# A change to a kernel

A Trainium2 kernel in raw Bass. Each change is traced through the code before it is run; then its result is given, and at the end why.

## The inputs

From the reference program:

~~~python
kernel_name = 'mk_adaln_d1_jaxref_r8_5775f3'
_drawn_inputs = setup_inputs
def setup_inputs(seed: int=0):
    np.random.seed(seed)
    _w = jnp.asarray
    def _L0_attn_setup():
        import jax, jax.numpy as jnp
        import numpy as np
        DT = 1.0
        N_HEAD = 16
        key = jax.random.key(seed)
        ks = jax.random.split(key, 10)
        B, T, D = (2, 256, 128)
        s = 1.0 / np.sqrt(D)
        return {'x': jax.random.normal(ks[0], (B, T, D), dtype=jnp.float32), 'Wq': jax.random.uniform(ks[1], (D, D), jnp.float32, -s, s), 'bq': jnp.zeros((D,), jnp.float32), 'Wk': jax.random.uniform(ks[2], (D, D), jnp.float32, -s, s), 'bk': jnp.zeros((D,), jnp.float32), 'Wv': jax.random.uniform(ks[3], (D, D), jnp.float32, -s, s), 'bv': jnp.zeros((D,), jnp.float32), 'Wo': jax.random.uniform(ks[4], (D, D), jnp.float32, -s, s), 'bo': jnp.zeros((D,), jnp.float32), 'alpha': jnp.float32(0.01)}
    _L0_attn_in = _L0_attn_setup()
    def _L0_ffn_setup():
        import jax, jax.numpy as jnp
        import numpy as np
        B, S, D = (2, 256, 128)
        E, K, F = (16, 2, 64)
        FS = 128
        key = jax.random.key(seed)
        ks = jax.random.split(key, 8)
        def w(k, shape, fan_in):
            return jax.random.normal(k, shape, jnp.float32) / np.sqrt(fan_in).astype(np.float32)
        return {'x': jax.random.normal(ks[0], (B, S, D), jnp.float32), 'Wr': w(ks[1], (D, E), D), 'Wg': w(ks[2], (E, D, F), D), 'Wu': w(ks[3], (E, D, F), D), 'Wd': w(ks[4], (E, F, D), F), 'Sg': w(ks[5], (D, FS), D), 'Su': w(ks[6], (D, FS), D), 'Sd': w(ks[7], (FS, D), FS)}
    _L0_ffn_in = _L0_ffn_setup()
    _L0_c = _w((lambda *s: np.random.randn(*s).astype(np.float32) * 0.05)(8, 128))
    _L0_wmod = _w((lambda *s: np.random.randn(*s).astype(np.float32) * 0.05)(128, 6 * 128) * 128 ** (-0.5))
    _d = {'L0_attn_x': _L0_attn_in['x'], 'L0_attn_Wq': _L0_attn_in['Wq'], 'L0_attn_bq': _L0_attn_in['bq'], 'L0_attn_Wk': _L0_attn_in['Wk'], 'L0_attn_bk': _L0_attn_in['bk'], 'L0_attn_Wv': _L0_attn_in['Wv'], 'L0_attn_bv': _L0_attn_in['bv'], 'L0_attn_Wo': _L0_attn_in['Wo'], 'L0_attn_bo': _L0_attn_in['bo'], 'L0_attn_alpha': _L0_attn_in['alpha'], 'L0_ffn_Wr': _L0_ffn_in['Wr'], 'L0_ffn_Wg': _L0_ffn_in['Wg'], 'L0_ffn_Wu': _L0_ffn_in['Wu'], 'L0_ffn_Wd': _L0_ffn_in['Wd'], 'L0_ffn_Sg': _L0_ffn_in['Sg'], 'L0_ffn_Su': _L0_ffn_in['Su'], 'L0_ffn_Sd': _L0_ffn_in['Sd'], 'L0_c': _L0_c, 'L0_wmod': _L0_wmod}
    _x0 = _d['L0_attn_x']
    _d['L0_attn_x'] = jax.random.normal(jax.random.fold_in(jax.random.key(seed), 1), (8, 256, 128), dtype=_x0.dtype)
    del _x0
    return _d
def setup_inputs(seed=0):
    import zlib
    import numpy as np
    out = dict(_drawn_inputs(seed))
    spreads = {'L0_attn_bq': (0.0, 0.8),
     'L0_attn_bk': (0.0, 0.8),
     'L0_attn_bv': (0.0, 0.564),
     'L0_attn_bo': (0.0, 0.313)}
    factors = {'L0_attn_Wq': 8.0,
     'L0_attn_Wk': 8.0,
     'L0_attn_Wv': 8.0,
     'L0_attn_Wo': 3.802,
     'L0_ffn_Wr': 3.323,
     'L0_ffn_Wg': 3.324,
     'L0_ffn_Wu': 3.144,
     'L0_ffn_Wd': 3.139}
    for name, (base, spread) in spreads.items():
        noise = np.random.default_rng([zlib.crc32(name.encode()), seed]).standard_normal(out[name].shape)
        drawn = base * np.exp(spread * noise) if base else spread * noise
        out[name] = jnp.asarray(drawn.astype(out[name].dtype))
    for name, factor in factors.items():
        out[name] = (out[name] * factor).astype(out[name].dtype)
    return out
~~~

## The kernel

This version passes the check below. Parts that the changes do not touch are left out, as marked.

~~~python
from contextlib import ExitStack
import numpy as np
import concourse.bass as bass
from concourse import mybir
F32 = mybir.dt.float32
F32R = mybir.dt.float32r
BF16 = mybir.dt.bfloat16
ALU = mybir.AluOpType
ACT = mybir.ActivationFunctionType
AX_X = mybir.AxisListType.X
P = 128
NB, SEQ, D = 8, 256, 128
HEADS, HD = 16, 8
E, FE, FS = 16, 64, 128
EPS = 1e-5
CHUNK = 512
NCHUNK = NB * SEQ // CHUNK
TT = CHUNK // P
BPC = CHUNK // SEQ
QUAD = 4
NG = HEADS // QUAD
STEPS = BPC * HEADS
QUADS = STEPS // QUAD
SLOTS = 4
VW, VD = 32, 9
NU = E * FE // P + FS // P
ROUTED = NU - 1
STACK = SLOTS * 16
PAIR = QUAD // 2
RING = 2 * QUAD
SB = QUAD
FR = 3
GU = 4
LAG_D = 3
NEG = -3.0e38
HUGE = 3.0e38
Q_HI, Q_LO, K_LO, K_HI = range(4)
SLOT_BLOCKS = ((Q_HI, K_HI), (Q_HI, K_LO), (Q_LO, K_HI), (Q_LO, K_LO))
SPLITS = ((), (), (0,), (1, 2), (3,), (4, 5), (6,), (7, 8))
W_Q, W_K, W_V, W_O = range(4)
B_Q, B_K, B_V, B_O = range(4)
SA, CA1, SB_, CB1, GA, GB = range(6)
def build(nc, x, c_t, w_attn, vecs, alpha, w_r, w_gu, w_d, w_mod, lag, ident, out):
    x_v = x.rearrange("(n p) d -> p n d", p=P)
    out_v = out.rearrange("(n p) d -> p n d", p=P)
    cw_dram = nc.dram_tensor("cw_dram", [NCHUNK, E, CHUNK], F32)
    with ExitStack() as ctx:
        def sb(name, shape, dt=F32):
            return ctx.enter_context(nc.sbuf_tensor(name, shape, dt))
        def sem(name):
            return ctx.enter_context(nc.semaphore(name))
# ... lines 52 to 54 left out
        wa_sb = sb("wa_sb", [P, 4, D])
        vec_sb = sb("vec_sb", [P, 4])
        wr_sb = sb("wr_sb", [P, E])
        wgu_sb = sb("wgu_sb", [P, NU, 2, P])
        wgu_hi = sb("wgu_hi", [P, NU, 2, P], F32R)
        wgu_lo = sb("wgu_lo", [P, NU, 2, P], F32R)
        wd_sb = sb("wd_sb", [P, NU, D])
        wd_hi = sb("wd_hi", [P, NU, D], F32R)
        wd_lo = sb("wd_lo", [P, NU, D], F32R)
        wmod_sb = sb("wmod_sb", [P, 6, D])
        ct_sb, silu_c = sb("ct_sb", [P, NB]), sb("silu_c", [P, NB])
        mod_t = sb("mod_t", [P, 6, NB])
        gate_s, gate_m = sb("gate_s", [P, 2, NB]), sb("gate_m", [P, 2, NB])
        bo2, ga_bo = sb("bo2", [P, 1]), sb("ga_bo", [P, NB])
        nhalf = sb("nhalf", [P, TT])
        x_all = sb("x_all", [P, NCHUNK * TT, D])
        stats, mv, var_e, rstd = (sb("stats", [P, TT, 6]), sb("mv", [P, TT, 2]),
                                  sb("var_e", [P, TT]), sb("rstd", [P, TT]))
        stats2, mv2, var_e2, rstd2 = (sb("stats2", [P, TT, 6]), sb("mv2", [P, TT, 2]),
                                      sb("var_e2", [P, TT]), sb("rstd2", [P, TT]))
        xn, xn2 = sb("xn", [P, TT, D]), sb("xn2", [P, TT, D])
        nmean, nmr = sb("nmean", [P, TT]), sb("nmr", [P, TT])
        nmean2, nmr2 = sb("nmean2", [P, TT]), sb("nmr2", [P, TT])
# ... lines 78 to 80 left out
        qk = sb("qk", [P, 4, CHUNK], F32R)
        qk_st = sb("qk_st", [P, 2, NG, CHUNK], F32R)
# ... lines 83 to 102 left out
        bank = [ctx.enter_context(nc.psum_tensor(f"bank{i}", [P, CHUNK], F32)) for i in range(8)]
        ps_s, ps_t, ps_o, ps_m = bank[0:SB], bank[SB:SB + 2], bank[6], bank[7]
        ps_gu, ps_y, ps_x = bank[0:GU], bank[GU:GU + 2], bank[6]
        s = {n: sem(n) for n in (
            "ld_x0 ld_x ld_mod ld_attn ld_decay ld_ffn nalpha_ok decay_raw decay_ok silu_ok modt_mm modt_ok "
            "bo_mm bo_ok gate_a gate_b gate_c gate_ok gabo_ok vone_ok pool_init lg_init whi_ok wlo_ok "
            "stats_ok mv_ok vare_ok rstd_ok nmean_ok nmr_ok xn_ok lnt_done h_ok qk_mm qk_hi_ok qk_lo_ok v_mm v_ok "
            "s_done ttr_done nd_done t_done exp_done pv_done ot_ok c_done rs_ok norm_ok "
# ... lines 111 to 115 left out
        s_st = [sem(f"stacked{g}") for g in range(NG)]
        s_cwb = [sem(f"cwb_in{u}") for u in range(ROUTED)]
        s_out = sem("out_written")
        block = ctx.enter_context(nc.Block())
        def of_chunk(ap, c):
            return ap[:, c, :]
        def xs_of(c):
            return x_all[:, c * TT:c * TT + TT, :]
        def seq_cols(b):
            return slice(b * SEQ, b * SEQ + SEQ)
        @block.sync
        def _(sp):
            sp.dma_start(x_all[:, 0:TT, :], x_v[:, 0:TT, :]).then_inc(s["ld_x0"], 16)
            for ap, dram in ((ct_sb[:], c_t), (wmod_sb[:], w_mod)):
                sp.dma_start(ap, dram).then_inc(s["ld_mod"], 16)
            for ap, dram in ((id_f[:], ident), (wa_sb[:], w_attn), (vec_sb[:], vecs)):
                sp.dma_start(ap, dram).then_inc(s["ld_attn"], 16)
            for ap, dram in ((decay[:], lag), (alpha_sb[:], alpha.to_broadcast([P, 1]))):
                sp.dma_start(ap, dram).then_inc(s["ld_decay"], 16)
            sp.dma_start(x_all[:, TT:, :], x_v[:, TT:, :]).then_inc(s["ld_x"], 16)
            for ap, dram in ((wr_sb[:], w_r), (wgu_sb[:], w_gu), (wd_sb[:], w_d)):
                sp.dma_start(ap, dram).then_inc(s["ld_ffn"], 16)
            def stack(c, g):
                if g == 0 or c == 0:
                    sp.wait_ge(s["qk_lo_ok"], c * 2 + 2)
                if c:
                    sp.wait_ge(s["s_done"], (c - 1) * STEPS + 8 * g + 8)
                for slot, (bq, bk) in enumerate(SLOT_BLOCKS):
                    sp.dma_start(qk_st[slot:P:SLOTS, :, g, :].bitcast(F32),
                                 qk[32 * g:32 * g + 32, bq:bk + 1:bk - bq, :].bitcast(F32)).then_inc(s_st[g], 16)
            def weights_out(c):
                sp.wait_ge(s["cwt_ok"], c + 1)
                sp.dma_start(cw_dram[c], cw_t[:]).then_inc(s["cw_out"], 16)
            def weights_in(c, u):
                if c:
                    sp.wait_ge(s["mul_done"], (c - 1) * ROUTED + u + 1)
                for k in range(2):
                    e = 2 * u + k
                    sp.dma_start(cwb[k * FE:k * FE + FE, u, :],
                                 cw_dram[c, e:e + 1, :].to_broadcast([FE, CHUNK])).then_inc(s_cwb[u], 16)
            for c in range(NCHUNK):
                for g in range(NG):
                    stack(c, g)
            weights_out(0)
            sp.wait_ge(s["cw_out"], 16)
            for u in range(ROUTED):
                weights_in(0, u)
            weights_out(1)
            for c in range(NCHUNK):
                for u in range(ROUTED):
                    if c + 1 < NCHUNK:
                        if u == 0:
                            sp.wait_ge(s["cw_out"], 16 * (c + 2))
                        weights_in(c + 1, u)
                    if u == 5 and c:
                        sp.wait_ge(s["y_added"], c)
                        sp.dma_start(out_v[:, (c - 1) * TT:c * TT, :], xs_of(c - 1)).then_inc(s_out, 16)
                if c + 2 < NCHUNK:
                    weights_out(c + 2)
            c = NCHUNK - 1
            sp.wait_ge(s["y_added"], c + 1)
            sp.dma_start(out_v[:, c * TT:c * TT + TT, :], xs_of(c)).then_inc(s_out, 16)
            sp.wait_ge(s_out, 16 * NCHUNK)
        @block.gpsimd
        def _(pool):
            nc.gpsimd.memset(nhalf[:], -0.5).then_inc(s["pool_init"], 1)
            nc.gpsimd.memset(lg[:], NEG).then_inc(s["lg_init"], 1)
            def rstd_of(c, mv_, var_, rstd_, ready, mid, done):
                pool.wait_ge(s[ready], c + 1)
                nc.gpsimd.tensor_scalar(var_[:], mv_[:, :, 1], 1.0, EPS, ALU.mult, ALU.add).then_inc(s[mid], 1)
                pool.wait_ge(s[mid], c + 1)
                nc.gpsimd.tensor_tensor(rstd_[:], var_[:], nhalf[:], ALU.pow).then_inc(s[done], 1)
            def shift_of(c, mv_, nmean_, rstd_, nmr_, ready, mid, done):
                nc.gpsimd.tensor_scalar(nmean_[:], mv_[:, :, 0], -1.0, None, ALU.mult).then_inc(s[mid], 1)
                pool.wait_ge(s[ready], c + 1)
                pool.wait_ge(s[mid], c + 1)
                nc.gpsimd.tensor_tensor(nmr_[:], nmean_[:], rstd_[:], ALU.mult).then_inc(s[done], 1)
            def ln1(c):
                rstd_of(c, mv, var_e, rstd, "mv_ok", "vare_ok", "rstd_ok")
                shift_of(c, mv, nmean, rstd, nmr, "rstd_ok", "nmean_ok", "nmr_ok")
            def ln2(c):
                rstd_of(c, mv2, var_e2, rstd2, "mv2_ok", "vare2_ok", "rstd2_ok")
                shift_of(c, mv2, nmean2, rstd2, nmr2, "rstd2_ok", "nmean2_ok", "nmr2_ok")
            def negdiff(i, q):
                for n in range(QUAD * q, QUAD * q + QUAD):
                    pool.wait_ge(s["ttr_done"], i * STEPS + n + 1)
                    for t in range(BPC):
                        last = nc.gpsimd.tensor_scalar(sc[:, n % RING, t, :], sc[:, n % RING, t, :], -1.0,
                                                       mx[:, n % RING, t:t + 1], ALU.mult, ALU.add)
                    last.then_inc(s["nd_done"], 1)
            def chunk(i):
                for q in range(QUADS):
                    negdiff(i, q)
                    if q == 0 and i < NCHUNK - 1:
                        ln1(i + 1)
                    if q == (4 if i == NCHUNK - 1 else 6) and i:
                        ln2(i - 1)
            pool.wait_ge(s["pool_init"], 1)
            ln1(0)
            nc.gpsimd.memset(v_one[:], 0.0).then_inc(s["pool_init"], 1)
            pool.wait_ge(s["pool_init"], 2)
            for k in range(2):
                cells = v_one[:, k, 0:TT * HEADS * VW].rearrange("p (a w) -> p a w", w=VW)
                nc.gpsimd.memset(cells[:, :, VD + HD:VD + HD + 1], 1.0).then_inc(s["vone_ok"], 1)
            for i in range(NCHUNK):
                chunk(i)
            for i in range(NCHUNK):
                for u in range(NU):
                    pool.wait_ge(s["ahi_ok"], i * NU + u + 1)
                    nc.gpsimd.tensor_tensor(act_lo[:, u % FR, :], act[:, u % FR, :],
                                            act_hi[:, u % FR, :].bitcast(F32), ALU.subtract).then_inc(s["alo_ok"], 1)
                    if i == 0 and u == 6:
                        ln2(NCHUNK - 1)
        @block.scalar
        def _(act_e):
            def affine(dst, src, at, scale, bias):
                return nc.scalar.activation(dst, src, ACT.Identity, bias=bias[:, at:at + 1],
                                            scale=scale[:, at:at + 1])
            def h1(c):
                act_e.wait_ge(s["lnt_done"], c + 1)
                for b in range(BPC):
                    last = affine(h_t[:, seq_cols(b)], ps_m[:, seq_cols(b)], c * BPC + b,
                                  mod_t[:, CA1, :], mod_t[:, SA, :])
                last.then_inc(s["h_ok"], 1)
            def xn_of(c, rstd_, nmr_, dst, ready, done, tiles=range(TT)):
                act_e.wait_ge(s[ready], c + 1)
                for t in tiles:
                    last = nc.scalar.activation(dst[:, t, :], x_all[:, c * TT + t, :], ACT.Identity,
                                                bias=nmr_[:, t:t + 1], scale=rstd_[:, t:t + 1])
                if tiles[-1] == TT - 1:
                    last.then_inc(s[done], 1)
            def qk_hi_of(c, i, ps):
                act_e.wait_ge(s["qk_mm"], c * 2 + i + 1)
                if c and i == 0:
                    act_e.wait_ge(s_st[NG - 1], c * STACK)
                nc.scalar.activation(qk[:, (Q_HI, K_HI)[i], :], ps[:], ACT.Identity,
                                     bias=vec_sb[:, (B_Q, B_K)[i]:(B_Q, B_K)[i] + 1],
                                     scale=1.0).then_inc(s["qk_hi_ok"], 1)
            def v_take(c, ps):
                act_e.wait_ge(s["v_mm"], c + 1)
                if c > 1:
                    act_e.wait_ge(s["pv_done"], (c - 1) * QUADS)
                cells = v_one[:, c % 2, 0:TT * HEADS * VW].rearrange("p (a w) -> p a w", w=VW)
                nc.scalar.activation(cells[:, :, VD:VD + HD], ps[:].rearrange("p (a d) -> p a d", d=HD),
                                     ACT.Copy).then_inc(s["v_ok"], 1)
# ... lines 261 to 275 left out
            def gated(c):
                act_e.wait_ge(s["wo_done"], c + 1)
                for b in range(BPC):
                    last = affine(res_t[:, seq_cols(b)], ps_m[:, seq_cols(b)], c * BPC + b, mod_t[:, GA, :], ga_bo)
                last.then_inc(s["rt_ok"], 1)
            def h2(c, parts=(0, 1)):
                act_e.wait_ge(s["ln2t_done"], c + 1)
                for k in parts:
                    dst, done = ((h2_t[:], "h2t_ok"), (of_chunk(h2_hi, c), "h2hi_ok"))[k]
                    for b in range(BPC):
                        last = affine(dst[:, seq_cols(b)], ps_m[:, seq_cols(b)], c * BPC + b,
                                      mod_t[:, CB1, :], mod_t[:, SB_, :])
                    last.then_inc(s[done], 1)
            def router_exp(c):
                act_e.wait_ge(s["ls_ok"], c + 1)
                nc.scalar.activation(ex[:], ex[:], ACT.Exp).then_inc(s["ex_ok"], 1)
            def weights_take(c):
                act_e.wait_ge(s["cwt_done"], c + 1)
                if c:
                    act_e.wait_ge(s["cw_out"], 16 * c)
                nc.scalar.activation(cw_t[:], ps_m[0:E, :], ACT.Copy).then_inc(s["cwt_ok"], 1)
            def split(k):
                if k == 0:
                    act_e.wait_ge(s["ld_ffn"], 48)
                nc.scalar.activation(wgu_hi[:, k, :, :], wgu_sb[:, k, :, :], ACT.Copy)
                nc.scalar.activation(wd_hi[:, k, :], wd_sb[:, k, :], ACT.Copy).then_inc(s["whi_ok"], 1)
# ... lines 302 to 307 left out
            def late(i, q):
                prev, nxt = i > 0, i < NCHUNK - 1
                if q == 0 and i > 1:
                    h2(i - 2)
                if q == 1 and prev:
                    out_t(i - 1, 1)
                if q == 2 and nxt:
                    h1(i + 1)
                if q == 3 and nxt:
                    qk_hi_of(i + 1, 0, ps_m)
                if q == 2 and not nxt:
                    attn_take(i - 1)
                if q == 6 and not nxt:
                    h2(i - 1)
                if q == 4 and prev and nxt:
                    gated(i - 1)
                if q == 5:
                    out_t(i, 0)
                if q == 6 and nxt:
                    v_take(i + 1, ps_m)
                if q == (7 if nxt else 5) and i > 1:
                    weights_take(i - 2)
            def chunk(i):
                prev, nxt = i > 0, i < NCHUNK - 1
                for q in range(QUADS):
                    early(i, q)
                    if q:
                        exps(i, q - 1, 0)
                    elif prev:
                        exps(i - 1, QUADS - 1, 0)
                    late(i, q)
                    if q:
                        exps(i, q - 1, 1)
                    elif prev:
                        exps(i - 1, QUADS - 1, 1)
                    if q == (7 if nxt else 5) and prev:
                        xn_of(i - 1, rstd2, nmr2, xn2, "nmr2_ok", "xn2_ok")
                    if q == 1 and nxt:
                        xn_of(i + 1, rstd, nmr, xn, "nmr_ok", "xn_ok")
                    if q == 3 and i > 1:
                        router_exp(i - 2)
                    if not prev:
                        for k in SPLITS[q]:
                            split(k)
            act_e.wait_ge(s["ld_mod"], 32)
            nc.scalar.activation(silu_c[:], ct_sb[:], ACT.Silu).then_inc(s["silu_ok"], 1)
            act_e.wait_ge(s["ld_decay"], 32)
            act_e.wait_ge(s["nalpha_ok"], 1)
            nc.scalar.activation(decay[:], decay[:], ACT.Exp, scale=nalpha[:, 0:1]).then_inc(s["decay_raw"], 1)
            act_e.wait_ge(s["modt_ok"], 2)
            h1(0)
            qk_hi_of(0, 0, ps_m)
            qk_hi_of(0, 1, ps_t[0])
            act_e.wait_ge(s["vone_ok"], 2)
            v_take(0, ps_t[1])
            act_e.wait_ge(s["gabo_ok"], 1)
            for i in range(NCHUNK):
                chunk(i)
# ... lines 366 to 368 left out
            def upper(i, u):
                act_e.wait_ge(s["act_ok"], i * NU + u + 1)
                if i or u >= FR:
                    act_e.wait_ge(s["down_done"], i * NU + u + 1 - FR)
                nc.scalar.activation(act_hi[:, u % FR, :], act[:, u % FR, :], ACT.Copy).then_inc(s["ahi_ok"], 1)
            def y_gated(c):
                act_e.wait_ge(s["down_done"], c * NU + NU)
                for b in range(BPC):
                    at = c * BPC + b
                    last = nc.scalar.activation(y_t[:, seq_cols(b)], ps_y[c % 2][:, seq_cols(b)], ACT.Identity,
                                                scale=mod_t[:, GB, at:at + 1])
                last.then_inc(s["yt_ok"], 1)
            c = NCHUNK - 1
            for i in range(NCHUNK):
                for u in range(NU):
# ... lines 384 to 386 left out
                    if u < ROUTED:
                        nc.scalar.activation(gate[:], gate[:], ACT.Silu).then_inc(s["silu_done"], 1)
                    else:
                        if n > 1:
                            act_e.wait_ge(s["act_ok"], n - 1)
                        nc.scalar.activation(gate_u[:, n % 2, :], gate[:], ACT.Silu).then_inc(s["silu_done"], 1)
                    if u:
                        upper(i, u - 1)
# ... lines 395 to 398 left out
                    if i == 0:
# ... lines 400 to 404 left out
                            gated(c)
                        if u == 5:
                            weights_take(c - 1)
                        if u >= 7:
                            xn_of(c, rstd2, nmr2, xn2, "nmr2_ok", "xn2_ok", ((0, 1), (2, 3))[u - 7])
                    if i == 1:
                        if u in (1, 2):
                            h2(c, (u - 1,))
                        if u == 8:
                            router_exp(c)
                    if i == 2 and u == 2:
                        weights_take(c)
            upper(c, NU - 1)
            y_gated(c)
        @block.vector
        def _(dve):
            def ln_stats(c, st, sem_st):
                for t in range(TT):
                    last = nc.vector.bn_stats(st[:, t, :], x_all[:, c * TT + t, :])
                last.then_inc(s[sem_st], 1)
            def ln_mean(c, st, mv_, sem_st, sem_mv):
                dve.wait_ge(s[sem_st], c + 1)
                for t in range(TT):
                    last = nc.vector.bn_aggr(mv_[:, t, :], st[:, t, :])
                last.then_inc(s[sem_mv], 1)
            def ln_apply0():
                dve.wait_ge(s["rstd_ok"], 1)
                for t in range(TT):
                    last = nc.vector.tensor_scalar(xn[:, t, :], x_all[:, t, :], mv[:, t, 0:1], rstd[:, t:t + 1],
                                                   ALU.subtract, ALU.mult)
                last.then_inc(s["xn_ok"], 1)
            def qk_lo_of(c, i, ps):
                dve.wait_ge(s["qk_hi_ok"], c * 2 + i + 1)
                bias = vec_sb[:, (B_Q, B_K)[i]:(B_Q, B_K)[i] + 1]
                nc.vector.scalar_tensor_tensor(qk[:, (Q_LO, K_LO)[i], :], ps[:], bias,
                                               qk[:, (Q_HI, K_HI)[i], :].bitcast(F32), ALU.add,
                                               ALU.subtract).then_inc(s["qk_lo_ok"], 1)
# ... lines 442 to 457 left out
            def h2_lo_of(c):
                dve.wait_ge(s["h2hi_ok"], c + 1)
                nc.vector.tensor_tensor(of_chunk(h2_lo, c), h2_t[:], of_chunk(h2_hi, c).bitcast(F32),
                                        ALU.subtract).then_inc(s["h2lo_ok"], 1)
# ... lines 462 to 497 left out
            def head(i, n):
                dve.wait_ge(s["s_done"], i * STEPS + n + 1)
                if i or n >= RING:
                    dve.wait_ge(s["t_done"], i * STEPS + n - RING + 1)
                for t in range(BPC):
                    last = nc.vector.tensor_tensor_reduce(
                        sc[:, n % RING, t, :], ps_s[n % SB][:, t * SEQ:t * SEQ + SEQ], decay[:, t, :],
                        1.0, NEG, ALU.mult, ALU.max, mx[:, n % RING, t:t + 1])
                last.then_inc(s["ttr_done"], 1)
            def route_a(c):
                r_take(c)
                r_top(c)
            def route_b(c):
                r_shift(c)
                r_fill(c)
                r_strike(c)
            def route_c(c):
                r_sum(c)
                r_inverse(c)
                r_keep(c)
                r_weight(c)
            def split(k):
                dve.wait_ge(s["whi_ok"], k + 1)
                nc.vector.tensor_tensor(wgu_lo[:, k, :, :], wgu_sb[:, k, :, :],
                                        wgu_hi[:, k, :, :].bitcast(F32), ALU.subtract)
                nc.vector.tensor_tensor(wd_lo[:, k, :], wd_sb[:, k, :], wd_hi[:, k, :].bitcast(F32),
                                        ALU.subtract).then_inc(s["wlo_ok"], 1)
# ... lines 525 to 533 left out
            def late(i, q):
                prev, nxt = i > 0, i < NCHUNK - 1
                if q == 0 and nxt:
                    if not prev:
                        dve.wait_ge(s["ld_x"], 16)
                    ln_stats(i + 1, stats, "stats_ok")
                    ln_mean(i + 1, stats, mv, "stats_ok", "mv_ok")
                if q == 5 and nxt:
                    qk_lo_of(i + 1, 1, ps_m)
                if q == (6 if nxt else 4) and prev:
                    ln_stats(i - 1, stats2, "stats2_ok")
                    ln_mean(i - 1, stats2, mv2, "stats2_ok", "mv2_ok")
                if q == 7 and not nxt:
                    h2_lo_of(i - 1)
                    route_a(i - 1)
                    route_b(i - 1)
                if i > 1:
                    if q == 1:
                        route_a(i - 2)
                        h2_lo_of(i - 2)
                    if q == 2:
                        route_b(i - 2)
                    if q == (4 if nxt else 3):
                        route_c(i - 2)
            def chunk(i):
                for q in range(QUADS):
                    head(i, QUAD * q)
                    early(i, q)
                    for n in range(QUAD * q + 1, QUAD * q + QUAD):
                        head(i, n)
                    late(i, q)
                    if i == 0:
                        for k in SPLITS[q]:
                            split(k)
            dve.wait_ge(s["ld_x0"], 16)
            ln_stats(0, stats, "stats_ok")
            ln_mean(0, stats, mv, "stats_ok", "mv_ok")
            dve.wait_ge(s["ld_decay"], 32)
            nc.vector.tensor_scalar(nalpha[:], alpha_sb[:], -1.0, None, ALU.mult).then_inc(s["nalpha_ok"], 1)
            dve.wait_ge(s["modt_mm"], 1)
            nc.vector.tensor_copy(mod_t[:, SA:SB_ + 1:SB_ - SA, :],
                                  ps_s[0][:, 0:2 * NB].rearrange("p (m b) -> p m b", m=2)).then_inc(s["modt_ok"], 1)
            nc.vector.tensor_scalar(mod_t[:, CA1:CB1 + 1:CB1 - CA1, :],
                                    ps_s[0][:, 2 * NB:4 * NB].rearrange("p (m b) -> p m b", m=2),
                                    1.0, None, ALU.add).then_inc(s["modt_ok"], 1)
            ln_apply0()
            gate = mod_t[:, GA:GB + 1, :]
            nc.vector.tensor_copy(gate, ps_s[0][:, 4 * NB:6 * NB].rearrange("p (m b) -> p m b", m=2)).then_inc(s["gate_a"], 1)
            dve.wait_ge(s["gate_a"], 1)
            nc.vector.tensor_scalar(gate_s[:], gate, 0.0, 2.0, ALU.is_ge, ALU.mult).then_inc(s["gate_b"], 1)
            dve.wait_ge(s["gate_b"], 1)
            nc.vector.tensor_scalar(gate_s[:], gate_s[:], -1.0, None, ALU.add).then_inc(s["gate_b"], 1)
            dve.wait_ge(s["gate_b"], 2)
            nc.vector.tensor_tensor(gate_m[:], gate, gate_s[:], ALU.mult).then_inc(s["gate_c"], 1)
            dve.wait_ge(s["gate_c"], 1)
            nc.vector.scalar_tensor_tensor(gate, gate_m[:], 0.25, gate_s[:], ALU.max, ALU.mult).then_inc(s["gate_ok"], 1)
            dve.wait_ge(s["decay_raw"], 1)
            nc.vector.tensor_scalar(decay[:], decay[:], float(HD) ** -0.5, None, ALU.mult).then_inc(s["decay_ok"], 1)
            qk_lo_of(0, 0, ps_m)
            qk_lo_of(0, 1, ps_t[0])
            dve.wait_ge(s["bo_mm"], 1)
            nc.vector.tensor_tensor(bo2[:], ps_s[1][:, 0:1], vec_sb[:, B_O:B_O + 1], ALU.add).then_inc(s["bo_ok"], 1)
            dve.wait_ge(s["bo_ok"], 1)
            dve.wait_ge(s["gate_ok"], 1)
            nc.vector.tensor_scalar(ga_bo[:], mod_t[:, GA, :], bo2[:, 0:1], None, ALU.mult).then_inc(s["gabo_ok"], 1)
            dve.wait_ge(s["lg_init"], 1)
            dve.wait_ge(s["decay_ok"], 1)
            for i in range(NCHUNK):
                chunk(i)
            def y_add(c):
                dve.wait_ge(s["yx_done"], c + 1)
                nc.vector.tensor_tensor(xs_of(c), xs_of(c), ps_x[:].rearrange("p (t d) -> p t d", t=TT),
                                        ALU.add).then_inc(s["y_added"], 1)
            c = NCHUNK - 1
            for i in range(NCHUNK):
                for u in range(NU):
# ... lines 610 to 620 left out
                    nc.vector.tensor_tensor(act[:, r, :], gate_u[:, n % 2, :], (gate if u < ROUTED else up)[:],
                                            ALU.mult).then_inc(s["act_ok"], 1)
                    if i and u == 5:
                        y_add(i - 1)
# ... lines 625 to 632 left out
                            ln_stats(c, stats2, "stats2_ok")
                            ln_mean(c, stats2, mv2, "stats2_ok", "mv2_ok")
                    if i == 1:
                        if u == 3:
                            h2_lo_of(c)
                        if u == 5:
                            route_a(c)
                        if u == 6:
                            route_b(c)
                    if i == 2 and u == 0:
                        route_c(c)
            y_add(c)
        @block.tensor
        def _(pe):
            def mm(o, l, r, start=True, stop=True, check=True, transpose=False):
                return nc.tensor.matmul(o, l, r, start=start, stop=stop, skip_group_check=not check,
                                        is_transpose=transpose or None)
            def transpose4(dst, src):
                for t in range(TT):
                    last = mm(dst[:, t * P:t * P + P], src[:, t, :], id_f[:], transpose=True)
                return last
            def tiles(ap):
                return ap[:].rearrange("p (t k) -> p t k", t=TT)
            def lnt(c):
                pe.wait_ge(s["xn_ok"], c + 1)
                transpose4(ps_m, xn).then_inc(s["lnt_done"], 1)
            def project(c, i, ps):
                pe.wait_ge(s["h_ok"], c + 1)
                mm(ps[:], wa_sb[:, (W_Q, W_K)[i], :], h_t[:]).then_inc(s["qk_mm"], 1)
            def project_v(c, ps):
                pe.wait_ge(s["h_ok"], c + 1)
                for t in range(TT):
                    last = mm(ps[:, t * P:t * P + P], h_t[:, t * P:t * P + P], wa_sb[:, W_V, :])
                last.then_inc(s["v_mm"], 1)
# ... lines 667 to 679 left out
            def turn(i, q, half):
                for n in range(QUAD * q + PAIR * half, QUAD * q + PAIR * half + PAIR):
                    pe.wait_ge(s["nd_done"], i * STEPS + n + 1)
                    if i or n >= 2:
                        pe.wait_ge(s["exp_done"], i * STEPS + n - 1)
                    for kt in range(BPC):
                        for qt in range(BPC):
                            at = kt * SEQ + qt * P
                            last = mm(ps_t[n % 2][:, at:at + P], sc[:, n % RING, qt, kt * P:kt * P + P], id_f[:],
                                      transpose=True)
                    last.then_inc(s["t_done"], 1)
# ... lines 691 to 716 left out
            def ln2t(c):
                pe.wait_ge(s["xn2_ok"], c + 1)
                transpose4(ps_m, xn2).then_inc(s["ln2t_done"], 1)
            def router(c):
                pe.wait_ge(s["h2t_ok"], c + 1)
                pe.wait_ge(s["h2hi_ok"], c + 1)
                for t in range(TT):
                    last = mm(ps_m[:, t * E:t * E + E], h2_t[:, t * P:t * P + P], wr_sb[:])
                last.then_inc(s["r_done"], 1)
            def weights_turn(c):
                pe.wait_ge(s["cw_ok"], c + 1)
                for t in range(TT):
                    last = mm(ps_m[0:E, t * P:t * P + P], cw[:, t, :], id_f[:], transpose=True)
                last.then_inc(s["cwt_done"], 1)
# ... lines 731 to 760 left out
            def late(i, q):
                nxt = i < NCHUNK - 1
                if q == 0 and i > 1:
                    if i > 2:
                        pe.wait_ge(s["cwt_ok"], i - 2)
                    else:
                        pe.wait_ge(s["norm_ok"], 2 * i - 1)
                    ln2t(i - 2)
                if q == 1 and i > 1:
                    router(i - 2)
                if q == 2 and nxt:
                    if i:
                        pe.wait_ge(s["norm_ok"], 2 * i)
                    else:
                        pe.wait_ge(s["qk_lo_ok"], 2)
                    lnt(i + 1)
                if q == 3 and nxt:
                    if i:
                        pe.wait_ge(s["at_ok"], i)
                    project(i + 1, 0, ps_m)
                if not nxt:
                    if q == 2:
                        attn_turn(i - 1)
                    if q == 3:
                        res_turn(i - 1)
                    if q == 5:
                        pe.wait_ge(s["x2_ok"], i)
                        weights_turn(i - 2)
                    if q == 6:
                        pe.wait_ge(s["norm_ok"], 2 * i + 1)
                        ln2t(i - 1)
                    if q == 7:
                        router(i - 1)
                if q == 4 and i and nxt:
                    pe.wait_ge(s["qk_lo_ok"], 2 * i + 3)
                    project_o(i - 1)
                if q == 6 and nxt:
                    if i:
                        pe.wait_ge(s["x2_ok"], i)
                    else:
                        pe.wait_ge(s["qk_lo_ok"], 4)
                    project_v(i + 1, ps_m)
                if q == 7 and i > 1 and nxt:
                    pe.wait_ge(s["norm_ok"], 2 * i + 1)
                    weights_turn(i - 2)
            def chunk(i):
                for q in range(QUADS):
                    scores(i, q)
                    early(i, q)
                    if q:
                        turn(i, q - 1, 0)
                    elif i:
                        turn(i - 1, QUADS - 1, 0)
                    if q > 1:
                        values(i, q - 2)
                    elif i:
                        values(i - 1, QUADS - 2 + q)
                    late(i, q)
                    if q:
                        turn(i, q - 1, 1)
                    elif i:
                        turn(i - 1, QUADS - 1, 1)
            pe.wait_ge(s["ld_mod"], 32)
            pe.wait_ge(s["silu_ok"], 1)
            for k, m in enumerate((0, 3, 1, 4, 2, 5)):
                last = mm(ps_s[0][:, k * NB:k * NB + NB], wmod_sb[:, m, :], silu_c[:])
            last.then_inc(s["modt_mm"], 1)
            pe.wait_ge(s["ld_attn"], 48)
            mm(ps_s[1][:, 0:1], wa_sb[:, W_O, :], vec_sb[:, B_V:B_V + 1]).then_inc(s["bo_mm"], 1)
            lnt(0)
            project(0, 0, ps_m)
            project(0, 1, ps_t[0])
            project_v(0, ps_t[1])
            pe.wait_ge(s["gabo_ok"], 1)
            pe.wait_ge(s["v_ok"], 1)
            for i in range(NCHUNK):
                chunk(i)
# ... lines 838 to 840 left out
            pe.wait_ge(s["wlo_ok"], NU)
            def part(i, u, half, done):
                dst, hi, lo = ps_gu[(2 * (i * NU + u) + half) % GU], of_chunk(h2_hi, i), of_chunk(h2_lo, i)
                mm(dst[:], wgu_hi[:, u, half, :], hi, stop=False)
                mm(dst[:], wgu_lo[:, u, half, :], hi, start=False, stop=False)
                mm(dst[:], wgu_hi[:, u, half, :], lo, start=False).then_inc(s[done], 1)
            def down(i, u):
                pe.wait_ge(s["alo_ok"], i * NU + u + 1)
# ... lines 849 to 860 left out
            for i in range(NCHUNK):
                if i:
                    pe.wait_ge(s["h2lo_ok"], i + 1)
                for u in range(NU):
# ... lines 865 to 888 left out
                            pe.wait_ge(s["x2_ok"], c + 1)
                            weights_turn(c - 1)
                    if i == 1:
                        if u == 1:
                            pe.wait_ge(s["cwt_ok"], c)
                            ln2t(c)
                        if u == 4:
                            router(c)
                    if i == 2 and u == 2:
                        pe.wait_ge(s["lg_ok"], c + 1)
                        weights_turn(c)
            for u in range(NU - LAG_D, NU):
                down(c, u)
            y_turn(c)
_OUT = ("out_0_dram", (NB * SEQ, D))
def kernel(**inputs):
# ... lines 905 to 911 left out
    w_gu = np.stack([by_unit(a["Wg"], a["Sg"]), by_unit(a["Wu"], a["Su"])], axis=2)
    w_d = np.concatenate([a["Wd"].reshape(E // 2, P, D), a["Sd"].reshape(1, P, D)]).transpose(1, 0, 2)
    def by_slot(w):
        return w.reshape(NG, QUAD, HD, *w.shape[1:]).swapaxes(0, 1).reshape(w.shape)
# ... lines 916 to 927 left out
    args = [nc.dram_tensor(k, v.shape, mybir.dt.from_np(v.dtype), kind="ExternalInput").ap()
            for k, v in arrays.items()]
    args.append(nc.dram_tensor(_OUT[0], _OUT[1], F32, kind="ExternalOutput").ap())
# ... lines 931 to 934 left out
~~~

## The check

Each version is built for the chip and then run in the instruction-level simulator with its race detector on. The run must end, and the outputs must be finite and agree with the reference within bounds. A version can fail by a data race, a semaphore race, a deadlock, NaN or inf, wrong values, a read of memory that it has not written, or a refusal by the build. The simulator fills memory that was never written with NaN and refuses most reads of bytes that still belong to an earlier tile.

## Change 1, to the kernel above

~~~diff
--- before.py
+++ after.py
@@ -36,10 +36,11 @@
 HUGE = 3.0e38
 Q_HI, Q_LO, K_LO, K_HI = range(4)
 SLOT_BLOCKS = ((Q_HI, K_HI), (Q_HI, K_LO), (Q_LO, K_HI), (Q_LO, K_LO))
-SPLITS = ((), (), (0,), (1, 2), (3,), (4, 5), (6,), (7, 8))
+SPLITS = ((), (0,), (1,), (2, 3), (4,), (5, 6), (7, 8), ())
 W_Q, W_K, W_V, W_O = range(4)
 B_Q, B_K, B_V, B_O = range(4)
 SA, CA1, SB_, CB1, GA, GB = range(6)
+GA_IN, SB_IN, CB_IN, GB_IN = range(2, 6)
 def build(nc, x, c_t, w_attn, vecs, alpha, w_r, w_gu, w_d, w_mod, lag, ident, out):
     x_v = x.rearrange("(n p) d -> p n d", p=P)
     out_v = out.rearrange("(n p) d -> p n d", p=P)
@@ -104,7 +105,7 @@
         ps_s, ps_t, ps_o, ps_m = bank[0:SB], bank[SB:SB + 2], bank[6], bank[7]
         ps_gu, ps_y, ps_x = bank[0:GU], bank[GU:GU + 2], bank[6]
         s = {n: sem(n) for n in (
-            "ld_x0 ld_x ld_mod ld_attn ld_decay ld_ffn nalpha_ok decay_raw decay_ok silu_ok modt_mm modt_ok "
+            "ld_x0 ld_x ld_mod ld_mod_b ld_attn ld_decay ld_ffn nalpha_ok decay_raw decay_ok silu_ok modt_mm modt_ok modb_mm modb_ok "
             "bo_mm bo_ok gate_a gate_b gate_c gate_ok gabo_ok vone_ok pool_init lg_init whi_ok wlo_ok "
             "stats_ok mv_ok vare_ok rstd_ok nmean_ok nmr_ok xn_ok lnt_done h_ok qk_mm qk_hi_ok qk_lo_ok v_mm v_ok "
             "s_done ttr_done nd_done t_done exp_done pv_done ot_ok c_done rs_ok norm_ok "
@@ -121,28 +122,38 @@
             return ap[:, c, :]
         def xs_of(c):
             return x_all[:, c * TT:c * TT + TT, :]
+        def stack_slot(eng, g, slot):
+            bq, bk = SLOT_BLOCKS[slot]
+            eng.dma_start(qk_st[slot:P:SLOTS, :, g, :].bitcast(F32),
+                          qk[32 * g:32 * g + 32, bq:bk + 1:bk - bq, :].bitcast(F32)).then_inc(s_st[g], 16)
         def seq_cols(b):
             return slice(b * SEQ, b * SEQ + SEQ)
         @block.sync
         def _(sp):
             sp.dma_start(x_all[:, 0:TT, :], x_v[:, 0:TT, :]).then_inc(s["ld_x0"], 16)
-            for ap, dram in ((ct_sb[:], c_t), (wmod_sb[:], w_mod)):
+            for ap, dram in ((ct_sb[:], c_t), (wmod_sb[:, SA:CA1 + 1, :], w_mod[:, SA:CA1 + 1, :])):
                 sp.dma_start(ap, dram).then_inc(s["ld_mod"], 16)
+            sp.dma_start(wmod_sb[:, GA_IN:, :], w_mod[:, GA_IN:, :]).then_inc(s["ld_mod_b"], 16)
             for ap, dram in ((id_f[:], ident), (wa_sb[:], w_attn), (vec_sb[:], vecs)):
                 sp.dma_start(ap, dram).then_inc(s["ld_attn"], 16)
             for ap, dram in ((decay[:], lag), (alpha_sb[:], alpha.to_broadcast([P, 1]))):
                 sp.dma_start(ap, dram).then_inc(s["ld_decay"], 16)
             sp.dma_start(x_all[:, TT:, :], x_v[:, TT:, :]).then_inc(s["ld_x"], 16)
-            for ap, dram in ((wr_sb[:], w_r), (wgu_sb[:], w_gu), (wd_sb[:], w_d)):
-                sp.dma_start(ap, dram).then_inc(s["ld_ffn"], 16)
+            def load_ffn():
+                for ap, dram in ((wr_sb[:], w_r), (wgu_sb[:], w_gu), (wd_sb[:], w_d)):
+                    sp.dma_start(ap, dram).then_inc(s["ld_ffn"], 16)
             def stack(c, g):
-                if g == 0 or c == 0:
+                if g == 0 and c:
                     sp.wait_ge(s["qk_lo_ok"], c * 2 + 2)
                 if c:
                     sp.wait_ge(s["s_done"], (c - 1) * STEPS + 8 * g + 8)
-                for slot, (bq, bk) in enumerate(SLOT_BLOCKS):
-                    sp.dma_start(qk_st[slot:P:SLOTS, :, g, :].bitcast(F32),
-                                 qk[32 * g:32 * g + 32, bq:bk + 1:bk - bq, :].bitcast(F32)).then_inc(s_st[g], 16)
+                for slot in range(SLOTS):
+                    stack_slot(sp, g, slot)
+            def stack_first():
+                sp.wait_ge(s["qk_hi_ok"], 2)
+                stack_slot(sp, 0, 0)
+                sp.wait_ge(s["qk_lo_ok"], 2)
+                stack_slot(sp, 0, 1)
             def weights_out(c):
                 sp.wait_ge(s["cwt_ok"], c + 1)
                 sp.dma_start(cw_dram[c], cw_t[:]).then_inc(s["cw_out"], 16)
@@ -155,7 +166,12 @@
                                  cw_dram[c, e:e + 1, :].to_broadcast([FE, CHUNK])).then_inc(s_cwb[u], 16)
             for c in range(NCHUNK):
                 for g in range(NG):
-                    stack(c, g)
+                    if c == 0 and g == 0:
+                        stack_first()
+                    else:
+                        stack(c, g)
+                    if c == 0 and g == 1:
+                        load_ffn()
             weights_out(0)
             sp.wait_ge(s["cw_out"], 16)
             for u in range(ROUTED):
@@ -194,7 +210,11 @@
                 rstd_of(c, mv, var_e, rstd, "mv_ok", "vare_ok", "rstd_ok")
                 shift_of(c, mv, nmean, rstd, nmr, "rstd_ok", "nmean_ok", "nmr_ok")
             def ln2(c):
+                ln2_root(c)
+                ln2_shift(c)
+            def ln2_root(c):
                 rstd_of(c, mv2, var_e2, rstd2, "mv2_ok", "vare2_ok", "rstd2_ok")
+            def ln2_shift(c):
                 shift_of(c, mv2, nmean2, rstd2, nmr2, "rstd2_ok", "nmean2_ok", "nmr2_ok")
             def negdiff(i, q):
                 for n in range(QUAD * q, QUAD * q + QUAD):
@@ -211,12 +231,12 @@
                     if q == (4 if i == NCHUNK - 1 else 6) and i:
                         ln2(i - 1)
             pool.wait_ge(s["pool_init"], 1)
-            ln1(0)
             nc.gpsimd.memset(v_one[:], 0.0).then_inc(s["pool_init"], 1)
             pool.wait_ge(s["pool_init"], 2)
             for k in range(2):
                 cells = v_one[:, k, 0:TT * HEADS * VW].rearrange("p (a w) -> p a w", w=VW)
                 nc.gpsimd.memset(cells[:, :, VD + HD:VD + HD + 1], 1.0).then_inc(s["vone_ok"], 1)
+            ln1(0)
             for i in range(NCHUNK):
                 chunk(i)
             for i in range(NCHUNK):
@@ -225,7 +245,9 @@
                     nc.gpsimd.tensor_tensor(act_lo[:, u % FR, :], act[:, u % FR, :],
                                             act_hi[:, u % FR, :].bitcast(F32), ALU.subtract).then_inc(s["alo_ok"], 1)
                     if i == 0 and u == 6:
-                        ln2(NCHUNK - 1)
+                        ln2_root(NCHUNK - 1)
+                    if i == 0 and u == 7:
+                        ln2_shift(NCHUNK - 1)
         @block.scalar
         def _(act_e):
             def affine(dst, src, at, scale, bias):
@@ -351,13 +373,18 @@
                             split(k)
             act_e.wait_ge(s["ld_mod"], 32)
             nc.scalar.activation(silu_c[:], ct_sb[:], ACT.Silu).then_inc(s["silu_ok"], 1)
+            act_e.wait_ge(s["modt_ok"], 2)
+            h1(0)
             act_e.wait_ge(s["ld_decay"], 32)
             act_e.wait_ge(s["nalpha_ok"], 1)
             nc.scalar.activation(decay[:], decay[:], ACT.Exp, scale=nalpha[:, 0:1]).then_inc(s["decay_raw"], 1)
-            act_e.wait_ge(s["modt_ok"], 2)
-            h1(0)
             qk_hi_of(0, 0, ps_m)
             qk_hi_of(0, 1, ps_t[0])
+            act_e.wait_ge(s["qk_hi_ok"], 2)
+            act_e.wait_ge(s["qk_lo_ok"], 1)
+            stack_slot(act_e, 0, 2)
+            act_e.wait_ge(s["qk_lo_ok"], 2)
+            stack_slot(act_e, 0, 3)
             act_e.wait_ge(s["vone_ok"], 2)
             v_take(0, ps_t[1])
             act_e.wait_ge(s["gabo_ok"], 1)
@@ -405,15 +432,16 @@
                             gated(c)
                         if u == 5:
                             weights_take(c - 1)
-                        if u >= 7:
-                            xn_of(c, rstd2, nmr2, xn2, "nmr2_ok", "xn2_ok", ((0, 1), (2, 3))[u - 7])
                     if i == 1:
-                        if u in (1, 2):
-                            h2(c, (u - 1,))
-                        if u == 8:
+                        if u < 2:
+                            xn_of(c, rstd2, nmr2, xn2, "nmr2_ok", "xn2_ok", ((0, 1), (2, 3))[u])
+                        if u in (4, 5):
+                            h2(c, (u - 4,))
+                    if i == 2:
+                        if u == 1:
                             router_exp(c)
-                    if i == 2 and u == 2:
-                        weights_take(c)
+                        if u == 5:
+                            weights_take(c)
             upper(c, NU - 1)
             y_gated(c)
         @block.vector
@@ -562,23 +590,23 @@
                     for n in range(QUAD * q + 1, QUAD * q + QUAD):
                         head(i, n)
                     late(i, q)
-                    if i == 0:
-                        for k in SPLITS[q]:
+                    if i == 0 and q:
+                        for k in SPLITS[q - 1]:
                             split(k)
             dve.wait_ge(s["ld_x0"], 16)
             ln_stats(0, stats, "stats_ok")
             ln_mean(0, stats, mv, "stats_ok", "mv_ok")
+            dve.wait_ge(s["modt_mm"], 1)
+            nc.vector.tensor_copy(mod_t[:, SA, :], ps_s[0][:, 0:NB]).then_inc(s["modt_ok"], 1)
+            nc.vector.tensor_scalar(mod_t[:, CA1, :], ps_s[0][:, NB:2 * NB], 1.0, None, ALU.add).then_inc(s["modt_ok"], 1)
+            ln_apply0()
             dve.wait_ge(s["ld_decay"], 32)
             nc.vector.tensor_scalar(nalpha[:], alpha_sb[:], -1.0, None, ALU.mult).then_inc(s["nalpha_ok"], 1)
-            dve.wait_ge(s["modt_mm"], 1)
-            nc.vector.tensor_copy(mod_t[:, SA:SB_ + 1:SB_ - SA, :],
-                                  ps_s[0][:, 0:2 * NB].rearrange("p (m b) -> p m b", m=2)).then_inc(s["modt_ok"], 1)
-            nc.vector.tensor_scalar(mod_t[:, CA1:CB1 + 1:CB1 - CA1, :],
-                                    ps_s[0][:, 2 * NB:4 * NB].rearrange("p (m b) -> p m b", m=2),
-                                    1.0, None, ALU.add).then_inc(s["modt_ok"], 1)
-            ln_apply0()
+            dve.wait_ge(s["modb_mm"], 1)
+            nc.vector.tensor_copy(mod_t[:, SB_, :], ps_s[1][:, 0:NB]).then_inc(s["modb_ok"], 1)
+            nc.vector.tensor_scalar(mod_t[:, CB1, :], ps_s[1][:, NB:2 * NB], 1.0, None, ALU.add).then_inc(s["modb_ok"], 1)
             gate = mod_t[:, GA:GB + 1, :]
-            nc.vector.tensor_copy(gate, ps_s[0][:, 4 * NB:6 * NB].rearrange("p (m b) -> p m b", m=2)).then_inc(s["gate_a"], 1)
+            nc.vector.tensor_copy(gate, ps_s[1][:, 2 * NB:4 * NB].rearrange("p (m b) -> p m b", m=2)).then_inc(s["gate_a"], 1)
             dve.wait_ge(s["gate_a"], 1)
             nc.vector.tensor_scalar(gate_s[:], gate, 0.0, 2.0, ALU.is_ge, ALU.mult).then_inc(s["gate_b"], 1)
             dve.wait_ge(s["gate_b"], 1)
@@ -592,7 +620,7 @@
             qk_lo_of(0, 0, ps_m)
             qk_lo_of(0, 1, ps_t[0])
             dve.wait_ge(s["bo_mm"], 1)
-            nc.vector.tensor_tensor(bo2[:], ps_s[1][:, 0:1], vec_sb[:, B_O:B_O + 1], ALU.add).then_inc(s["bo_ok"], 1)
+            nc.vector.tensor_tensor(bo2[:], ps_s[2][:, 0:1], vec_sb[:, B_O:B_O + 1], ALU.add).then_inc(s["bo_ok"], 1)
             dve.wait_ge(s["bo_ok"], 1)
             dve.wait_ge(s["gate_ok"], 1)
             nc.vector.tensor_scalar(ga_bo[:], mod_t[:, GA, :], bo2[:, 0:1], None, ALU.mult).then_inc(s["gabo_ok"], 1)
@@ -633,13 +661,13 @@
                             ln_stats(c, stats2, "stats2_ok")
                             ln_mean(c, stats2, mv2, "stats2_ok", "mv2_ok")
                     if i == 1:
-                        if u == 3:
+                        if u == 6:
                             h2_lo_of(c)
-                        if u == 5:
+                        if u == 7:
                             route_a(c)
-                        if u == 6:
+                        if u == 8:
                             route_b(c)
-                    if i == 2 and u == 0:
+                    if i == 2 and u == 3:
                         route_c(c)
             y_add(c)
         @block.tensor
@@ -822,15 +850,19 @@
                         turn(i - 1, QUADS - 1, 1)
             pe.wait_ge(s["ld_mod"], 32)
             pe.wait_ge(s["silu_ok"], 1)
-            for k, m in enumerate((0, 3, 1, 4, 2, 5)):
+            for k, m in enumerate((SA, CA1)):
                 last = mm(ps_s[0][:, k * NB:k * NB + NB], wmod_sb[:, m, :], silu_c[:])
             last.then_inc(s["modt_mm"], 1)
+            pe.wait_ge(s["ld_mod_b"], 16)
+            for k, m in enumerate((SB_IN, CB_IN, GA_IN, GB_IN)):
+                last = mm(ps_s[1][:, k * NB:k * NB + NB], wmod_sb[:, m, :], silu_c[:])
+            last.then_inc(s["modb_mm"], 1)
             pe.wait_ge(s["ld_attn"], 48)
-            mm(ps_s[1][:, 0:1], wa_sb[:, W_O, :], vec_sb[:, B_V:B_V + 1]).then_inc(s["bo_mm"], 1)
             lnt(0)
             project(0, 0, ps_m)
             project(0, 1, ps_t[0])
             project_v(0, ps_t[1])
+            mm(ps_s[2][:, 0:1], wa_sb[:, W_O, :], vec_sb[:, B_V:B_V + 1]).then_inc(s["bo_mm"], 1)
             pe.wait_ge(s["gabo_ok"], 1)
             pe.wait_ge(s["v_ok"], 1)
             for i in range(NCHUNK):
@@ -889,12 +921,12 @@
                             pe.wait_ge(s["x2_ok"], c + 1)
                             weights_turn(c - 1)
                     if i == 1:
-                        if u == 1:
+                        if u == 3:
                             pe.wait_ge(s["cwt_ok"], c)
                             ln2t(c)
-                        if u == 4:
+                        if u == 6:
                             router(c)
-                    if i == 2 and u == 2:
+                    if i == 2 and u == 5:
                         pe.wait_ge(s["lg_ok"], c + 1)
                         weights_turn(c)
             for u in range(NU - LAG_D, NU):
~~~

### Trace

1. The hunks, in order:
- `SPLITS` shifts earlier. `GA_IN, SB_IN, CB_IN, GB_IN = range(2, 6)` is new.
- Semaphores `ld_mod_b modb_mm modb_ok` are added.
- `stack_slot` is factored out. The `w_mod` load is cut at block 2, `load_ffn` is issued after `stack(0,1)`, and `stack_first` puts slots 0 and 1 on SP.
- Pool: `ln2` is divided, `ln1(0)` follows the `v_one` memsets, and the tail shift is at u=7.
- ACT: `h1(0)` precedes the decay Exp, slots 2 and 3 of group 0 are issued from ACT, and tail work is later.
- DVE: splits trail by one q, the modulation is taken from banks 0 and 1, bo is taken from bank 2, and tail routing is later.
- PE: two modulation groups, the bo matmul after `project_v`, and tail transposes and router later.

2. Modulation values. Old column order was weights 0,3,1,4,2,5. New `ps_s[0]` has weights 0,1, copied to SA and, plus 1.0, to CA1. New `ps_s[1]` has weights 3,4,2,5, with NB=8: columns 0:8 to SB_, 8:16 plus 1 to CB1, 16:32 to GA and GB. These are the same pairings. The loads cover blocks 0:2 (`ld_mod` 32 with `ct_sb`) and 2:6 (`ld_mod_b` 16), and PE waits for each before its matmuls. Each matmul is a single start/stop, so clearing a bank's bits harms no open sum.

3. Does anyone read SB_ or CB1 before it is written, since nothing waits on `modb_ok`? `h1(0)` uses rows 0 and 1 only, behind `modt_ok` 2. The first `h2` is inside the chunks, after ACT's `gabo_ok` wait. `gabo_ok` comes from a later DVE instruction, after the DVE waits on `gate_a`, `gate_b`, `gate_c` and `gate_ok`. The Trainium skill gives the Vector engine a strict FIFO queue, and its drain warning concerns a dependent read without a semaphore. The SB_ and CB1 writes are followed by several instructions whose completion is waited, and no DVE instruction reads those two rows. `gabo_ok` covers them.

4. Start banks. DVE reads bank 0 while PE writes bank 1: different banks. DVE reads bank 1 behind `modb_mm`. bo goes to bank 2, read behind `bo_mm`. Scores reuse banks 0 to 3 only after PE's `gabo_ok`, which follows all three reads. Bank 7 runs lnt, h1, project, hi, lo; bank 4 runs project, hi, lo. Both keep their old chains.

5. Start cycle? DVE: `modt_mm`, rows 0 and 1, `rstd_ok`, `xn_ok`, then `nalpha_ok`, `modb_mm`, gates, `decay_raw`. Pool reaches `ln1(0)` after memsets that wait only on `pool_init` 1 and 2. PE passes `ld_mod_b` and `ld_attn` (DMAs), then lnt needs `xn_ok`. ACT needs `modt_ok` 2, `lnt_done`, then `nalpha_ok`, giving `decay_raw`. DVE then does `qk_lo` behind `qk_hi_ok` 1 and 2. ACT's waits on `qk_lo_ok` 1 and 2 need nothing later from ACT. `bo_mm` follows `project_v`, which needs only `h_ok` 1; DVE then gives `gabo_ok`, and `v_take` gives `v_ok`. No cycle.

6. Stack sources. Slot 0 reads blocks 0 and 3, behind `qk_hi_ok` 2. Slot 1 reads 0 and 2, behind `qk_lo_ok` 2. Slot 2 reads 1 and 3, behind ACT's hi 2 and lo 1. Slot 3 reads 1 and 2, behind lo 2. Groups 1 to 3 follow SP's lo wait, so dropping the `c == 0` repeat loses nothing. ACT waits on its own hi semaphore before its DMA reads, as needed.

7. Can `s_st[0]` be met by a wrong mix, now that SP and ACT both raise it? Four DMAs give exactly 64 = `STACK`; only all four reach it. The next increments, in `stack(1,0)`, follow `qk_lo_ok` 4 and `s_done` 8, hence all group-0 scores. The exact wait inside `scores` is left out. The skill warns about intermediate values of a shared DMA semaphore, but a full-total wait is not an intermediate value.

8. Are ACT's DMAs finished reading `qk` before chunk 1 overwrites it? `qk_hi_of(1,0)` waits `s_st[3]` 64, which says nothing about ACT's queue. It also waits `qk_mm` 3, from `project(1,0)` at q=3, after PE's group-0 scores. Those consume all four slots, so their input dependency covers slots 2 and 3; the wait line itself is not printed. Groups 1 to 3 stay wholly on SP.

9. FFN load and splits. ACT at q=1 waits `ld_ffn` 48; SP issues that after `stack(0,1)`, which waits for nothing in the chunk. ACT splits k=0 at q=1, 1 at q=2, 2 and 3 at q=3, and 7 and 8 at q=6. DVE does the same set one q later: 0 at q=2, 7 and 8 at q=7. All nine are done, so `wlo_ok` reaches 9. For DVE q=7, ACT q=6 needs `v_mm` 2, from PE behind `qk_lo_ok` 4, which DVE gave at q=5. No cycle. `router` reads `wr_sb` behind `h2t_ok`, downstream of ACT's 48 wait.

10. Pool tail. Root at (0,6), shift at (0,7). The nmean multiply reads `mv2` after Pool already passed `mv2_ok` 4; `nmr2` waits `rstd2_ok` 4 and `nmean2_ok` 4. ACT's old readers, `xn_of(2)`, precede the `ahi_ok` values Pool waited for.

11. Tail to PE. ACT writes `xn2` at (1,0) and (1,1), PE `ln2t(3)` at (1,3) behind `xn2_ok` 4 and `cwt_ok` 3. ACT `h2` at (1,4) and (1,5); PE router at (1,6) behind both h2 semaphores; DVE `h2_lo` at (1,6), `route_a` at (1,7), `route_b` at (1,8). ACT exp at (2,1), DVE `route_c` at (2,3), PE `weights_turn` at (2,5) behind `lg_ok` 4 and `cw_ok` 4, ACT take at (2,5). Each producer comes at the same or an earlier unit. Bank 7 passes transpose, ACT read, router, DVE take, turn, ACT take under those waits. The bodies of the `r_` helpers are left out.

12. Is chunk 3's data late enough to hang? PE at i=3 waits `h2lo_ok` 4, raised at (1,6). SP's `weights_out(3)` waits `cwt_ok` 4 from ACT (2,5); `cw_out` 64 precedes `weights_in(3,u)`. `weights_take(3)` waits `cw_out` 48: `weights_out(2)` was issued after SP's c=0 loop, whose last wait is `mul_done` 8. Nothing at (2,5) needs chunk 3's `cwb`. SP's held-up output of chunk 1 has no consumer on an engine. No cycle.

13. Weighing: no printed fault. The riskiest new access is ACT's pair of DMAs from `qk`, closed at the source by `act_e.wait_ge(s["qk_lo_ok"], 2)` with the earlier hi and lo waits, and at reuse by the 64 total on `s_st[0]` ahead of the scores. The residue is the unseen wait in `scores`. The forecast is a pass.

Verdict before the run: it passes the check (chance of passing: 84 in 100).

### Result

The version failed with a data race.

~~~text
RaceCondition: Single-core race (core 0)
WRITE(mv) without proper synchronization with prior op READ(mv) which is Pool instruction #13, but this WRITE is only synchronized with Pool instructions through #12.
Prior Instruction I-266 :  PL TensorScalarPtr out=[dt.float32@nmean_set:[[4, 128], [1, 4]]] in=[dt.float32@mv_set:[[8, 128], [2, 4]], -1] op0=AluOpType.mult reverse0=False op1=AluOpType.bypass reverse1=False apply_transpose=False is_tensor_scalar_addr=False is_scalar_tensor_tensor=False is_tensor_tensor_scan=False negate_second_output=False  update:S[nmean_ok]++1
Current Instruction I-1519 : DVE BNStatsAggregate wait:S[stats_ok]>=2 out=[dt.float32@mv_set:[[8, 128], [1, 2]]] in=[dt.float32@stats_set:[[24, 128], [1, 6]]] 
~~~

## Trying a fix

Prior I-266, Pool #13, is the `nmean` multiply of `ln1(0)`, reading `mv`. Current I-1519 is DVE's `bn_aggr` of chunk 1, waiting `stats_ok` 2 and overwriting `mv`. DVE's only wait on `ln1(0)`'s results is `rstd_ok` 1 in `ln_apply0`, the instruction before the multiply: through #12. Before the change, `ln1(0)` preceded the `v_one` memsets, so `vone_ok` 2, `v_ok` and the scores ordered the multiply before DVE's first head. Moving it behind them set off the race. The repair must order chunk 1's statistics after `ln1(0)`. Waiting `nmr_ok` 1 beside `ld_x` does so, since `nmr` follows `nmean_ok` 1; it also orders the next `nmr` write through `mv_ok` 2, and keeps the moved line. Later `mv` writes and `mv2` follow `nmr_ok` and `nmr2_ok` consumers.

~~~diff
--- before.py
+++ after.py
@@ -565,4 +565,5 @@
                     if not prev:
                         dve.wait_ge(s["ld_x"], 16)
+                        dve.wait_ge(s["nmr_ok"], 1)
                     ln_stats(i + 1, stats, "stats_ok")
                     ln_mean(i + 1, stats, mv, "stats_ok", "mv_ok")
~~~

With `nmr_ok` 1 awaited, both `mv` readers in `ln1(0)` have finished before `bn_aggr` of chunk 1 writes. Pool reaches `nmr` from `mv_ok` 1, `rstd_ok` 1 and `nmean_ok` 1, none needing a later DVE instruction, so no cycle forms. The second `nmr_ok` increment follows `mv_ok` 2 and so this wait. No memory is added. The remaining risk is a second race hidden by the first, likely around ACT's stack DMAs or the left-out tail lines. Chance of passing: 84 in 100.

The patched version passed the check.

The run confirms that ordering chunk 1's `mv` write behind `ln1(0)` removes the race and that nothing else in the check fails; the patched version was not run on a chip. It cures the fault and keeps every line of the change. It gives up the overlap of that write with Pool's `nmr` multiply, one instruction more than `mv` needs, and, standing before `ln_stats`, it also holds back chunk 1's `bn_stats`, which do not touch `mv`. Waiting `nmean_ok` 1 there, or placing the wait in `ln_apply0`, were other choices.

## Why change 1 failed

The deciding rule is the check's: an overwrite by another engine needs a completion signal that covers the earlier read. The order of the Pool block had supplied it before the change. A chip also lacks the order, but by the printed code no result suffers: `ln_apply0` normalizes chunk 0 from `mv` and `rstd`, no printed line reads chunk 0's `nmr`, and `ln1(1)` rewrites `nmean` and `nmr`. On a chip, not run.

The trace in hindsight. Step 5 was incomplete, though its finding of no cycle stands. It followed "Pool reaches `ln1(0)` after memsets" only as a question of cycles and never asked what the old position had ordered. Step 10 traced the `nmean` multiply for the tail `mv2` but not for chunk 0's `mv`. Step 13 then said "no printed fault", which is false, and called the ACT DMAs the riskiest access.

The printed code was enough to raise the fault. `late` at q=0 calls `ln_mean(i + 1, stats, mv, ...)`. Heads 0 to 3 skip the `t_done` wait, because `if i or n >= RING` is false with `RING` 8, and no printed DVE wait there follows `nd_done`. The body of DVE's `early` is left out; the message shows that it gives no such order either. The first printed wait on `nmr_ok` asks for 2, in ACT's `xn_of(1)`, so nothing printed waited for 1.

The run bears out the trace's other closings as far as the check reaches: the patched version keeps those lines and passed.

To carry over. When a block moves past an instruction whose semaphore other engines wait on, list every read and write in the block that this semaphore used to cover. For each, find a remaining order, by a signal that proves that access complete, that reaches the next access on another engine that conflicts with it: in SBUF, for a read, the buffer's next writer, and for a write, its next readers or writer; in PSUM, any next access to the same bank and quadrant, reads included.
